# Causal self- and cross-attention followed by modulated, folded feed-forward layers with normalisation

A Trainium2 kernel in raw Bass, and a series of changes to it. Each change is traced through the code, then its result is given.

The kernel runs three phases: `attention_phase` over the 8 batch items, `fusion_phase`, which builds folded layer weights, and `ffn_phase` over 4 blocks of 512 rows. In the attention phase the four compute engines walk the event list of `schedule`, while `sync` issues the loads: `tensor` fills PSUM banks with projections, scores and transposes, `vector` puts negated row maxima into `nmax`, `scalar` takes the exponentials, and `gpsimd` splits inputs into high and low parts. One iteration joins the cross-attention of item b (`cross`) with the self-attention of the next item (`nxt`) and the first projections of the one after it (`proj`). `Plan` assigns each product a bank, and `Banks` orders its use through `wait_free`, `wait_full` and `wait_drained`. Other buffers are ordered by counted semaphores of their own, such as `nmax` under `s_max`, or by these bank waits.

## The inputs

The reference program's inputs, by name, type and shape:

~~~text
x: float32 [8, 256, 512]
ctx_512: float32 [8, 256, 128]
L0_attn_Wq: float32 [512, 512]
L0_attn_Wk: float32 [512, 128]
L0_attn_Wv: float32 [512, 128]
L0_attn_Wo: float32 [512, 512]
L0_xattn_Wq: float32 [512, 512]
L0_xattn_Wkv_expand: float32 [1024, 128]
L0_xattn_Wout: float32 [512, 512]
L0_ffn_amp_w: float32 [512, 512]
L0_ffn_amp_b: float32 [512]
L0_ffn_ph_w: float32 [512, 512]
L0_ffn_ph_b: float32 [512]
L0_ffn_ent_w: float32 [2, 512, 2048]
L0_ffn_ent_b: float32 [2, 2048]
L0_ffn_ent_pw: float32 [2, 2048, 512]
L0_ffn_ent_pb: float32 [2, 512]
L0_ffn_path_w: float32 [2, 2, 512, 512]
L0_ffn_path_b: float32 [2, 2, 512]
L0_ffn_phase: float32 [2, 2, 512]
L0_ffn_ln3_g: float32 [2, 512]
L0_ffn_ln3_b: float32 [2, 512]
L0_ffn_ln4_g: float32 [2, 512]
L0_ffn_ln4_b: float32 [2, 512]
~~~

## The kernel

This version passes the check below. Parts that the changes do not touch are left out, as marked.

~~~python
from contextlib import ExitStack
import concourse.bass as bass
from concourse import mybir
F32 = mybir.dt.float32
F32R = mybir.dt.float32r
BF16 = mybir.dt.bfloat16
ALU = mybir.AluOpType
ACT = mybir.ActivationFunctionType
AX = mybir.AxisListType
P = 128
B, S, D = 8, 256, 512
L = 128
NH, HD = 16, 32
NKV = 4
KT = D // P
TT = S // P
HG = P // HD
NG = NH // HG
EW = 4 * D
ET = EW // P
NL, NP = 2, 2
BT = 4
NB = B * S // (BT * P)
EPS = 1e-5
SCALE = HD ** -0.5
MASKED = -1e30
SQRT_HALF = 0.5 ** 0.5
PI = 3.141592653589793
MOD_LINKS = 8
KV = NKV * HD
OFF_K = 0
OFF_V = OFF_K + KT * KV
OFF_Q = OFF_V + KT * KV
OFF_CKV = OFF_Q + KT * D
OFF_WO = OFF_CKV + 2 * D
OFF_CQ = OFF_WO + KT * D
OFF_COUT = OFF_CQ + KT * D
W_ATT = OFF_COUT + KT * D
OFF_AMP, OFF_PH = 0, KT * D
OFF_ENT = [2 * KT * D, 4 * KT * D]
OFF_PATH = [3 * KT * D, 5 * KT * D]
W_FFN = 6 * KT * D
class Plan:
    def __init__(self, full, drained, s_hi=None):
        self.full, self.drained = full + [s_hi], drained + [None]
        self.base = [1] * len(self.full)
# ... lines 47 to 49 left out
        self.ring = 0
    def after(self, it=0):
        p = Plan(self.full[:-1], self.drained[:-1], self.full[-1])
        p.base = [b + it * n + c for b, n, c in zip(self.base, self.per, self.count)]
        p.ring = self.ring
        return p
# ... lines 56 to 63 left out
    def bank(self, name):
        return self.at[name][0]
# ... lines 66 to 72 left out
class Banks:
    def __init__(self, eng, plan, it):
        self.eng, self.plan, self.it = eng, plan, it
    def wait_free(self, name):
        self.eng.wait_ge(self.plan.drained[self.plan.bank(name)], self.plan.value(self.it, name) - 1)
    def wait_full(self, name):
        self.eng.wait_ge(self.plan.full[self.plan.bank(name)], self.plan.value(self.it, name))
    def wait_hi(self, name):
        self.wait_full(("hi", name))
    def wait_drained(self, name):
        self.eng.wait_ge(self.plan.drained[self.plan.bank(name)], self.plan.value(self.it, name))
    def filled(self, name, ins):
        ins.then_inc(self.plan.full[self.plan.bank(name)], 1)
    def drain(self, name, ins):
        ins.then_inc(self.plan.drained[self.plan.bank(name)], 1)
def groups_of(cross, nxt):
    return (list(range(NG)) if cross else []) + (list(range(NG, 2 * NG)) if nxt else [])
def schedule(cross, nxt, proj):
    n = len(groups_of(cross, nxt))
    ev = []
    if cross:
        ev += [("ck", 0), ("ck", 1), ("wo", 0), ("wo", 1)]
    if nxt:
        ev += [("sv", 0), ("sv", 1)]
    if cross:
        ev += [("x1t", 0)]
    if nxt:
        ev += [("sq", 1)]
    if cross:
        ev += [("x1t", 1)]
    if nxt:
        ev += [("sq", 2)]
    if cross:
        ev += [("cq", 0), ("cq", 1)]
    for i in range(n + 2):
        ev.append(("step", i))
        if i == 0 and cross:
            ev += [("cq", 2), ("cq", 3), ("ck", 2), ("ck", 3)] + [("cv", t) for t in range(TT)]
        if i == 0 and nxt:
            ev.append(("sq", 3))
        if i == 0 and not cross:
            ev.append(("weights", 0))
        if i == 1 and not cross:
            ev.append(("weights", 1))
        if i == n - 2 and cross and nxt:
            ev.append(("wout", 0))
        if i == n - 1 and cross and nxt:
            ev.append(("wout", 1))
        if i == n and proj:
            ev.append(("sk", 0))
    if cross and not nxt:
        ev += [("wout", 0), ("wout", 1)]
    if proj:
        ev.append(("sq", 0))
    return ev
N_RING = 5
T_BANKS, O_BANK = (5, 6), 7
SPLIT = ("sk", "sq", "ck", "x1t", "cq")
def attention_plan(plan, cross, nxt, proj):
    def ring(name):
        plan.take(name, plan.ring % N_RING)
        plan.ring += 1
# ... lines 135 to 150 left out
    return plan
def wait_alone(eng, sem, value, s_passed):
    eng.wait_ge(sem, value)
    eng.sem_inc(s_passed, 1)
def split_products(t, out, lhs, rhs, kts, first=True, last=True):
    for n, k in enumerate(kts):
        for m, (a, b) in enumerate(((0, 0), (0, 1), (1, 0))):
# ... lines 158 to 160 left out
def build(nc, A):
    with ExitStack() as whole:
        def sem(name):
            return whole.enter_context(nc.semaphore(name))
        def sb(ctx, name, shape, dt=F32):
            return ctx.enter_context(nc.sbuf_tensor(name, shape, dt))
        banks = [whole.enter_context(nc.psum_tensor(f"bank{i}", [P, 512], F32)) for i in range(8)]
# ... lines 168 to 172 left out
        with ExitStack() as ctx:
            W = sb(ctx, "w_ffn", [P, 2, W_FFN], F32R)
# ... lines 175 to 180 left out
def attention_phase(nc, ctx, sb, sem, A, banks, x2, ident, s_const, s_passed):
    W = sb(ctx, "w_att", [P, 2, W_ATT], F32R)
# ... lines 183 to 192 left out
    PW = S // 2 + S
    RING = 2 * HG
# ... lines 195 to 226 left out
    PRO = [("sk", 0), ("sq", 0)]
# ... lines 228 to 231 left out
    FIRST, LOOP, SECOND_LAST, LAST = (0, 1, 1), (1, 1, 1), (1, 1, 0), (1, 0, 0)
# ... lines 233 to 241 left out
    def every_iteration(eng, body):
# ... lines 243 to 246 left out
        body(B - 1, plan_7, *LAST)
    def group_number(b, groups, i):
        return b * (2 * NG) + (NG + groups[i] + 1)
    x2f = x2[:, :, :].rearrange("p t d -> p (t d)")
# ... lines 251 to 261 left out
    KEYS, QUERIES, VALUES = 1, 1 + KT, 2 + KT
    LOTS = [(0, KEYS), (KEYS, VALUES), (VALUES, VALUES + 6), (VALUES + 6, len(pieces))]
    with nc.Block() as block:
        @block.sync
        def _(q):
# ... lines 267 to 286 left out
            load("x", 0)
            def next_loads(b, last):
                wait_alone(q, s_cs, b + 1, s_passed)
                load("ctx", b + 1)
                if not last:
                    wait_alone(q, s_xs, b + 2, s_passed)
                    load("xT", b + 2)
                wait_alone(q, s_norm, b * (2 * TT) + 2 * TT, s_passed)
                load("x", b + 1)
            with q.Fori(0, B - 2) as b:
# ... lines 297 to 299 left out
        def _(g):
            plan_pro.begin(g)
            g.memset(ident[:, :], 0.0).then_inc(s_const, 1)
            g.memset(ident16[:, :], 0.0).then_inc(s_const, 1)
            g.memset(mask16[:, :, :], 0.0).then_inc(s_const, 1)
            g.memset(half[:, :], -0.5).then_inc(s_const, 1)
            g.wait_ge(s_const, 4)
# ... lines 307 to 311 left out
            def split(hi, lo, raw, s_h, s_l, n):
                g.tensor_scalar(hi, raw, 1.0, 1.0, ALU.mult, ALU.mult).then_inc(s_h, 1)
                g.wait_ge(s_h, n)
                g.tensor_tensor(lo, raw, hi.bitcast(F32), ALU.subtract).then_inc(s_l, 1)
            def split_x(b):
                wait_alone(g, s_xT, b * 16 + 16, s_passed)
                split(xT[:, 0, :, :], xT[:, 1, :, :], xT_raw[:, :, :], s_xh, s_xs, b)
            def split_ctx(b):
                wait_alone(g, s_ctx, b * 16 + 16, s_passed)
                split(ctxT[:, 0, :], ctxT[:, 1, :], ctx_raw[:, :], s_ch, s_cs, b + 1)
            def body(b, plan, cross, nxt, proj):
                k = Banks(g, plan, b)
                groups = groups_of(cross, nxt)
                def copies(i):
                    n = group_number(b, groups, i)
                    wait_alone(g, s_rden, n, s_passed)
                    src = rden[:, i % 2, :, :].rearrange("p (j o) t -> p t j o", o=1).broadcast_to([P, TT, HG, HD])
                    g.tensor_scalar(rwide[:, i % 2, :, :].rearrange("p t (j d) -> p t j d", j=HG), src, 1.0, 1.0, ALU.mult, ALU.mult).then_inc(s_wide, 1)
                def split_output(i):
                    k.wait_drained(("O", i))
                    g.sem_inc(s_passed, 1)
                    oT = oT_cross if groups[i] < NG else oT_self
                    t = groups[i] % NG
                    split(oT[:, 0, t, :], oT[:, 1, t, :], o32[:, i % 2, :], s_oh, s_os, group_number(b, groups, i))
                def rstd_of(ai, i):
                    n = b * (2 * TT) + (ai * TT + i + 1)
                    wait_alone(g, s_agg, n, s_passed)
                    g.tensor_scalar(rstd[:, i, 0:1], mv[:, i, 1:2], EPS, None, ALU.add).then_inc(s_var, 1)
                    g.wait_ge(s_var, n)
                    g.tensor_tensor(rstd[:, i, 1:2], rstd[:, i, 0:1], half[:, :], ALU.pow).then_inc(s_rstd, 1)
                for kind, i in schedule(cross, nxt, proj):
                    if kind == "wo":
                        rstd_of(0, i)
                    elif kind == "wout":
                        rstd_of(1, i)
                    elif kind == "step":
                        if 1 <= i <= len(groups):
                            copies(i - 1)
                        if i >= 2:
                            split_output(i - 2)
                    elif (kind, i) == ("sq", KT - 1) and proj:
                        k.wait_full((kind, i))
                        split_x(b + 2)
                        if not cross:
                            split_ctx(0)
                    elif (kind, i) == ("cv", TT - 1) and nxt:
                        k.wait_full((kind, i))
                        split_ctx(b + 1)
            every_iteration(g, body)
        @block.scalar
        def _(s):
            def weights(lot):
                for n, off, raw in pieces[slice(*lot)]:
                    s.wait_ge(s_wraw[n], 16)
# ... lines 366 to 396 left out
            projection(k, "sq", 0)
            def body(b, plan, cross, nxt, proj):
                k = Banks(s, plan, b)
                groups = groups_of(cross, nxt)
                def step(i):
                    if 1 <= i <= len(groups):
                        k.wait_full(("T", i - 1, 0))
                        k.drain(("T", i - 1, 0), s.activation(probT[:, ((i - 1) % 2) * HG, :], banks[plan.bank(("T", i - 1, 0))][:, 0:PW], ACT.Copy))
                    if i >= len(groups):
                        return
                    for j in range(HG):
                        slot = (i % 2) * HG + j
                        s.wait_ge(s_max, b * (2 * NG * HG) + (NG + groups[i]) * HG + j + 1)
                        bank = banks[plan.bank(("S", i, j))]
                        s.activation(prob[:, slot, 0:P], bank[:, 0:P], ACT.Exp, bias=nmax[:, slot, 0:1], accum_out=den[:, i % 2, j, 0:1])
                        k.drain(("S", i, j), s.activation(prob[:, slot, P:PW], bank[:, P:PW], ACT.Exp, bias=nmax[:, slot, 1:2],
                                                          accum_out=den[:, i % 2, j, 1:2]))
                for kind, i in schedule(cross, nxt, proj):
                    if kind == "step":
                        step(i)
                    elif kind == "weights":
                        weights(LOTS[2 + i])
                    else:
                        projection(k, kind, i)
            every_iteration(s, body)
        @block.vector
        def _(v):
            def weights(lot):
                for i in range(*lot):
                    _, off, raw = pieces[i]
# ... lines 427 to 452 left out
            def body(b, plan, cross, nxt, proj):
                k = Banks(v, plan, b)
                groups = groups_of(cross, nxt)
                def maxima(i, j):
                    slot = (i % 2) * HG + j
                    k.wait_full(("S", i, j))
                    bank = banks[plan.bank(("S", i, j))]
                    v.tensor_reduce(nmax[:, slot, 0:1], bank[:, 0:P], AX.X, ALU.max, negate=True)
                    v.tensor_reduce(nmax[:, slot, 1:2], bank[:, P:PW], AX.X, ALU.max, negate=True).then_inc(s_max, 1)
                def probT_tile(i, j):
                    k.wait_full(("T", i, j))
                    k.drain(("T", i, j), v.tensor_copy(probT[:, (i % 2) * HG + j, :], banks[plan.bank(("T", i, j))][:, 0:PW]))
                def reciprocals(i):
                    k.wait_drained(("S", i, HG - 1))
                    v.reciprocal(rden[:, i % 2, :, :], den[:, i % 2, :, :]).then_inc(s_rden, 1)
                def output(i):
# ... lines 469 to 471 left out
                    v.tensor_copy(rT[:, i % 2, :], bank[:, S:2 * S]).then_inc(s_rT, 1)
                    v.wait_ge(s_rT, n)
                    if i >= 2:
                        v.wait_ge(s_os, n - 2)
                    k.drain(("O", i), v.tensor_tensor(o32[:, i % 2, :], bank[:, 0:S], rT[:, i % 2, :], ALU.mult))
                def step(i):
                    n = len(groups)
                    if i < n:
                        maxima(i, 0)
                    if 1 <= i <= n:
                        probT_tile(i - 1, 1)
                    if i < n:
                        for j in range(1, HG):
                            maxima(i, j)
                    if 1 <= i <= n:
                        reciprocals(i - 1)
                    if i >= 2:
                        output(i - 2)
                    if 1 <= i <= n:
                        probT_tile(i - 1, 2)
                        probT_tile(i - 1, 3)
                def add_and_measure(ai, i):
# ... lines 494 to 497 left out
                    else:
                        v.wait_ge(s_norm, b * (2 * TT) + (i + 1))
                    k.drain(name, v.tensor_tensor(xres[:, i, :], banks[plan.bank(name)][:, :], xres[:, i, :], ALU.add))
                    k.wait_drained(name)
                    v.bn_stats(stats[:, i, :], xres[:, i, :]).then_inc(s_bn, 1)
                    wait_alone(v, s_bn, n, s_passed)
                    v.bn_aggr(mv[:, i, :], stats[:, i, :]).then_inc(s_agg, 1)
                def normalise(ai, i, out):
                    v.wait_ge(s_rstd, b * (2 * TT) + (ai * TT + i + 1))
                    v.tensor_scalar(out, xres[:, i, :], mv[:, i, 0:1], rstd[:, i, 1:2], ALU.subtract, ALU.mult).then_inc(s_norm, 1)
                ready = None
                for kind, i in schedule(cross, nxt, proj):
# ... lines 510 to 525 left out
            every_iteration(v, body)
            v.wait_ge(s_norm, B * 2 * TT)
        @block.tensor
        def _(t):
# ... lines 530 to 553 left out
            t.wait_ge(s_wlo, KEYS)
            projection(k, "sk", 0)
            t.wait_ge(s_wlo, QUERIES)
            projection(k, "sq", 0)
            t.wait_ge(s_wlo, VALUES)
            t.wait_ge(s_const, 7)
            def body(b, plan, cross, nxt, proj):
                k = Banks(t, plan, b)
                groups = groups_of(cross, nxt)
                def scores(i):
                    g = groups[i] % NG
                    qT, kT = (cqT, lambda h: ckT[:, h, g, :]) if groups[i] < NG else (sqT, lambda h: skT[:, h, :])
                    if groups[i] < NG:
                        k.wait_drained(("cq", g))
                        k.wait_drained(("ck", g))
                    elif g > 0:
                        k.wait_drained(("sq", g))
                    bank = [banks[plan.bank(("S", i, j))] for j in range(HG)]
                    for j in range(HG):
                        k.wait_free(("S", i, j))
                        diag = bank[j][:, :].rearrange("p (a b c) -> p a b c", a=2, b=2)[:, :, 0, :]
                        t.matmul(diag, ident16[:, :], mask16[:, :, :], start=True, stop=False, skip_group_check=True)
                    for qt in range(TT):
                        for m, (x, y) in enumerate(((0, 0), (0, 1), (1, 0))):
                            for j in range(HG):
                                rows = slice(HD * j, HD * (j + 1))
                                ins = t.matmul(bank[j][:, P * qt:P * qt + P * (qt + 1)], qT[rows, x, g, qt * P:(qt + 1) * P],
                                               kT(y)[rows, 0:P * (qt + 1)], start=False, stop=qt == TT - 1 and m == 2, skip_group_check=True)
                                if qt == TT - 1 and m == 2:
                                    k.filled(("S", i, j), ins)
                def transposes(i, j):
                    k.wait_drained(("S", i, j))
                    k.wait_free(("T", i, j))
                    bank = banks[plan.bank(("T", i, j))]
                    for c in range(3):
                        ins = t.transpose(bank[:, c * P:(c + 1) * P], prob[:, (i % 2) * HG + j, c * P:(c + 1) * P], ident[:, :])
                    k.filled(("T", i, j), ins)
                def outputs(i):
                    g = groups[i] % NG
                    k.wait_free(("O", i))
                    bank = banks[O_BANK]
                    for j in range(HG):
                        k.wait_drained(("T", i, j))
                    for kt in range(2):
                        for j in range(HG):
                            v_ = cv[:, kt, HD * (HG * g + j):HD * (HG * g + j + 1)] if groups[i] < NG else sv[:, kt, HD * j:HD * (j + 1)]
                            t.matmul(bank[HD * j:HD * (j + 1), kt * P:S], v_, probT[:, (i % 2) * HG + j, kt * S:S + kt * P],
                                     start=kt == 0, stop=kt == 1, skip_group_check=True)
                    t.wait_ge(s_wide, group_number(b, groups, i))
                    for qt in range(TT):
                        ins = t.transpose(bank[:, S + qt * P:S + (qt + 1) * P], rwide[:, i % 2, qt, :], ident[:, :])
                    k.filled(("O", i), ins)
                def project_out(ai, i):
                    name, off, oT = ((("wo", i), OFF_WO, oT_self), (("wout", i), OFF_COUT, oT_cross))[ai]
                    k.wait_free(name)
                    for c in range(KT):
                        if i == 0:
                            t.wait_ge(s_os, b * (2 * NG) + (ai * NG + c + 1))
                        ins = split_products(t, banks[plan.bank(name)][:, :], lambda h, c: oT[:, h, c, i * P:(i + 1) * P],
                                             lambda h, c: weight(off, h, c, 0, D), [c], first=c == 0, last=c == KT - 1)
                    k.filled(name, ins)
                for kind, i in schedule(cross, nxt, proj):
# ... lines 616 to 630 left out
                    elif kind == "x1t":
                        t.wait_ge(s_norm, b * (2 * TT) + (i + 1))
                        k.wait_free((kind, i))
                        for c in range(KT):
                            ins = t.transpose(banks[plan.bank((kind, i))][:, c * P:(c + 1) * P], xres[:, i, c * P:(c + 1) * P], ident[:, :])
                        k.filled((kind, i), ins)
                    elif kind != "weights":
# ... lines 638 to 642 left out
                        if (kind, i) == ("cq", 0):
                            for u in range(TT):
                                k.wait_drained(("x1t", u))
                        projection(k, kind, i)
            every_iteration(t, body)
def fusion_phase(nc, ctx, sb, sem, A, banks, W, bias, x2, xT, ident, s_passed):
    R, HR = 4, 2
# ... lines 650 to 656 left out
    NM = NP * KT
# ... lines 658 to 680 left out
    MOD_BANKS = (KT + 1, KT + 2)
    layers = W[:, :, 2 * KT * D:].rearrange("p h (l z c) -> p h l z c", l=NL, z=2)
    gates = W[:, :, 0:2 * KT * D].rearrange("p h (l c) -> p h l c", l=2)
    SUM_LINKS = 3 + 3 * KT
    AUX = 2 * KT
    FIN = 3 * KT
    AHEAD = {s_lo.name: R, s_prod.name: R, s_tile.name: 1, s_acc.name: 1, s_t32.name: 1}
    ahead = lambda s_: AHEAD[s_.name]
    def own(k):
        return slice(k * P, (k + 1) * P)
    with nc.Block() as block:
        @block.sync
        def _(q):
            q.dma_start(mod[:, :], A["phase"]).then_inc(s_phase, 16)
            with q.Fori(0, NL) as l:
                def load(kt):
                    wait_alone(q, s_lo, l * ET + (kt + 1 - R + ahead(s_lo)), s_passed)
                    wait_alone(q, s_prod, l * ET + (kt + 1 - R + ahead(s_prod)), s_passed)
                    q.dma_start(raw[:, kt % R, 0, :], A["ent_wT"][l, kt * P:(kt + 1) * P, :]).then_inc(s_raw[kt % R], 16)
                    q.dma_start(raw[:, kt % R, 1, :], A["ent_pw"][l, kt * P:(kt + 1) * P, :]).then_inc(s_raw[kt % R], 16)
                def load_aux(n):
                    if n < 2:
                        wait_alone(q, s_t32, l * KT + ahead(s_t32), s_passed)
                    elif n - 2 < KT:
                        wait_alone(q, s_wlo, l * (2 * KT) + (n - 1), s_passed)
                    else:
                        wait_alone(q, s_t32, l * KT + (n - 1 - KT + ahead(s_t32)), s_passed)
                    if n < KT:
                        q.dma_start(aux[:, n % 2, 0, :], A["gate_w"][l, n * P:(n + 1) * P, :]).then_inc(s_aux[n % 2], 16)
                    else:
                        k = n - KT
                        q.dma_start(aux[:, n % 2, :, :], A["path_w"][l, :, k * P:(k + 1) * P, :].rearrange("w p d -> p w d")).then_inc(s_aux[n % 2], 16)
                for kt in range(R):
                    load(kt)
                q.dma_start(eb[:, :], A["ent_b"][l]).then_inc(s_eb, 16)
                load_aux(0)
                load_aux(1)
                wait_alone(q, drained[KT], l + 1, s_passed)
                q.dma_start(pbias[:, :, :], A["path_b"][l].partition_broadcast(P)).then_inc(s_small, 16)
                q.dma_start(ebias[:, :], A["ent_pb"][l].partition_broadcast(P)).then_inc(s_small, 16)
                for kt in range(R, ET):
                    load(kt)
                    if kt % 2 and (kt - R) // 2 + 2 < AUX:
                        load_aux((kt - R) // 2 + 2)
        @block.gpsimd
        def _(g):
            for s_, n in ((s_lo, R), (s_prod, R), (s_tile, 1), (s_acc, 1), (s_t32, 1), (drained[KT], 1)):
                for _ in range(n):
                    g.sem_inc(s_, 1)
            for s_ in full:
                g.sem_inc(s_, 1)
            g.memset(ones[:, :], 1.0).then_inc(s_ones, 1)
            with g.Fori(0, NL) as l:
                for kt in range(ET):
                    if kt == 0:
                        g.wait_ge(s_eb, l * 16 + 16)
                        g.wait_ge(full[KT], l + 1)
                    else:
                        g.wait_ge(s_acc, l * (ET - 1) + (kt - 1 + ahead(s_acc)))
                    wait_alone(g, s_raw[kt % R], l * (32 * ET // R) + 32 * (kt // R + 1), s_passed)
                    out = acc if kt == 0 else prod
                    g.tensor_scalar(out[:, :], raw[:, kt % R, 1, :], eb[:, kt:kt + 1], 1.0, ALU.mult, ALU.mult).then_inc(s_prod, 1)
                    g.wait_ge(s_prod, l * ET + (kt + 1 + ahead(s_prod)))
                    if kt >= 1:
                        g.tensor_tensor(acc[:, :], acc[:, :], prod[:, :], ALU.add).then_inc(s_acc, 1)
        @block.scalar
        def _(s):
            s.preload_act_table_set("silu_and_others")
            for i in range(BT):
                s.wait_ge(s_xt, i + 1)
                s.activation(xT[:, 0, :, i * P:(i + 1) * P], banks[i][:, :].rearrange("p (k s) -> p k s", k=KT), ACT.Copy).then_inc(s_xhi, 1)
            s.wait_ge(s_mod, MOD_LINKS - 1)
            s.activation(mod[:, :], mod[:, :], ACT.Sin).then_inc(s_sin, 1)
            with s.Fori(0, NL) as l:
                def finished(z, k):
                    if z:
                        s.wait_ge(s_t32, l * KT + (k + 1 + ahead(s_t32)))
                    else:
                        s.wait_ge(full[k], l + 2)
                    s.activation(layers[:, 0, l, z, k * D:(k + 1) * D], t32[:, k % 2, :] if z else banks[k][:, :], ACT.Copy).then_inc(s_whi, 1)
                for kt in range(ET):
                    s.wait_ge(s_raw[kt % R], l * (32 * ET // R) + 32 * (kt // R + 1))
                    if kt == HR - 1:
                        s.wait_ge(full[KT - 1], l + 1)
                    else:
                        s.wait_ge(s_tile, l * (ET - 1) + (max(kt - HR + 1, 0) + ahead(s_tile)))
                    s.activation(tile[:, kt % HR, 0, :, :], raw[:, kt % R, :, :], ACT.Copy).then_inc(s_hi, 1)
                    if kt in (1, 3, 5, 7):
                        n = kt // 2
                        s.wait_ge(s_aux[n % 2], l * (16 * AUX // 2) + 16 * (n // 2 + 1))
                        s.activation(gates[:, 0, l, n * D:(n + 1) * D], aux[:, n % 2, 0, :], ACT.Copy).then_inc(s_whi, 1)
                    if kt in (10, 12, 14):
                        finished(1, (kt - 10) // 2)
                finished(1, KT - 1)
                for m in range(KT):
                    finished(0, m)
        @block.vector
        def _(v):
# ... lines 779 to 783 left out
            for i in range(BT):
# ... lines 785 to 787 left out
                if i == 0:
                    M = 1.5 * 2 ** 23
# ... lines 790 to 799 left out
            with v.Fori(0, NL) as l:
                def spread():
                    col = mod[:, :].rearrange("p (l c o) -> p l c o", l=NL, o=1)[:, l, :, :].broadcast_to([P, NM, P])
                    v.wait_ge(s_wlo, l * (2 * KT) + 1)
                    one = ident[:, :].rearrange("p (o j) -> p o j", o=1).broadcast_to([P, NM, P])
                    v.tensor_tensor(diag[:, :, :], one, col, ALU.mult).then_inc(s_diag, 1)
                def path_bias():
                    v.wait_ge(s_small, l * 32 + 32)
# ... lines 808 to 850 left out
        def _(t):
            for i in range(BT):
                for c in range(KT):
                    ins = t.transpose(banks[i][:, c * P:(c + 1) * P], x2[:, i, c * P:(c + 1) * P], ident[:, :])
                ins.then_inc(s_xt, 1)
            with t.Fori(0, NL) as l:
                for kt in range(ET):
                    t.wait_ge(s_lo, l * ET + (kt + 1 + ahead(s_lo)))
                    for m in range(KT):
                        if kt == 0:
                            t.wait_ge(drained[m], l + 1)
                        ins = split_products(t, banks[m][:, :], lambda h, c: tile[:, kt % HR, h, 0, m * P:(m + 1) * P],
                                             lambda h, c: tile[:, kt % HR, h, 1, :], [0], first=kt == 0, last=kt == ET - 1)
                        if kt == 0:
                            t.matmul(banks[m][:, own(m)], ident[:, :], ident[:, :], start=False, stop=False, skip_group_check=True)
                        if kt == ET - 1:
                            ins.then_inc(full[m], 1)
                    if kt < ET - 1:
                        ins.then_inc(s_tile, 1)
                    if kt == 5:
                        t.wait_ge(s_ones, 1)
                        t.wait_ge(s_diag, l + 1)
                        t.wait_ge(s_t32, l * KT + ahead(s_t32))
                        for w in range(NP):
                            ins = t.matmul(banks[MOD_BANKS[w]][:, :], ones[:, :], diag[:, w * KT:(w + 1) * KT, :], start=True, stop=True)
                        ins.then_inc(s_mfull, 1)
                t.wait_ge(s_acc, l * (ET - 1) + (ET - 1 + ahead(s_acc)))
                t.wait_ge(drained[KT], l + 1)
                t.matmul(banks[KT][:, :], ones[:, :], acc[:, :], start=True, stop=True).then_inc(full[KT], 1)
def ffn_order(last):
    UN = 2 * NL * BT
# ... lines 882 to 890 left out
def ffn_phase(nc, ctx, sb, sem, A, banks, W, bias, x2, xT, ident, s_passed):
    BS = BT * P
    UN = 2 * NL * BT
# ... lines 894 to 898 left out
    HT = 4
# ... lines 900 to 902 left out
    NCOL = 2 * KT + 2 * (2 * NL - 1) * KT
# ... lines 904 to 918 left out
    s_norm = sem("s3_norm")
    s_hhi, s_hlo = sem("s3_hhi"), sem("s3_hlo")
    s_res = sem("s3_res")
    s_g, s_sum = sem("s3_g"), sem("s3_sum")
    s_fin = sem("s3_fin")
    s_out = sem("s3_out")
    full = [sem(f"s3_full{i}") for i in range(8)]
    drained = [sem(f"s3_drained{i}") for i in range(8)]
    LN = UN + BT
    plan_pro = Plan(full, drained)
    def ring(plan, names):
        for name in names:
            plan.take(name, plan.ring % 8)
            plan.ring += 1
        return plan
    ring(plan_pro, [(w, m) for m in range(KT) for w in ("ph", "amp")])
    plan_body = ring(plan_pro.after(), ffn_order(False)).loop()
    assert plan_body.ring % 8 == plan_pro.ring % 8
    plan_last = ring(plan_body.after(NB - 2), ffn_order(True))
    def every_block(eng, body):
        with eng.Fori(0, NB - 1) as b:
            body(b, plan_body, False)
        body(NB - 1, plan_last, True)
# ... lines 942 to 947 left out
    with nc.Block() as block:
        @block.sync
        def _(q):
            q.dma_start(xb[:, :, :], x2[:, BT:2 * BT, :]).then_inc(s_xb, 16)
            q.dma_start(cols[:, :], A["cols"]).then_inc(s_cols, 16)
            q.dma_start(lng[:, :], A["ln_g"].partition_broadcast(P)).then_inc(s_ln, 16)
            q.dma_start(lnb[:, :], A["ln_b"].partition_broadcast(P)).then_inc(s_ln, 16)
            out = A["out"].rearrange("b (t p) d -> (b t) p d", p=P)
            blocks = x2[:, :, :].rearrange("p (b t) d -> p b t d", t=BT)
            def body(b, plan, load):
                if load:
                    Banks(q, plan, b).wait_full(("xt", BT - 1))
                    q.sem_inc(s_passed, 1)
                    q.dma_start(xb[:, :, :], blocks[:, b + 2, :, :]).then_inc(s_xb, 16)
                for i in range(BT):
                    wait_alone(q, s_fin, b * BT + (i + 1), s_passed)
                    q.dma_start(out[b * BT + i], y[:, i, :]).then_inc(s_out, 16)
            with q.Fori(0, NB - 2) as b:
                body(b, plan_body, True)
            body(NB - 2, plan_body, False)
            body(NB - 1, plan_last, False)
            q.wait_ge(s_out, 16 * NB * BT + 1)
        @block.gpsimd
        def _(g):
            g.memset(nhalf[:, :], -0.5).then_inc(s_c, 1)
            g.memset(angles[:, 0:1], PI / 2).then_inc(s_c, 1)
            g.memset(angles[:, 1:2], -0.25).then_inc(s_c, 1)
            plan_pro.begin(g)
            g.sem_inc(s_out, 1)
            g.wait_ge(s_c, 4)
            g.wait_ge(s_ln, 32)
            def body(b, plan, last):
                def rstd_of(n):
                    i = (n - 1) % BT
                    m = b * LN + n
                    wait_alone(g, s_agg, m, s_passed)
                    g.tensor_scalar(rstd[:, i, 0:1], mv[:, i, 1:2], EPS, None, ALU.add).then_inc(s_var, 1)
                    g.wait_ge(s_var, m)
                    g.tensor_tensor(rstd[:, i, 1:2], rstd[:, i, 0:1], nhalf[:, :], ALU.pow).then_inc(s_rstd, 1)
                def lo(u):
                    i = u % BT
                    g.wait_ge(s_hhi, b * (UN - BT) + (u + 1))
                    g.tensor_tensor(hT[:, 1, :, i * P:(i + 1) * P], ht[:, u % HT, :, :],
                                    hT[:, 0, :, i * P:(i + 1) * P].bitcast(F32), ALU.subtract).then_inc(s_hlo, 1)
                def residual(i):
                    x = x2[:, b * BT + i, :]
                    g.tensor_tensor(x, x, lnb[:, :], ALU.add).then_inc(s_res, 1)
                spare = (0, 1, UN - 2, UN - 1)
                for u in range(UN):
                    if 2 <= u < UN - BT + 2:
                        lo(u - 2)
                    rstd_of(u + 1)
                    if u in spare:
                        residual(spare.index(u))
                for i in range(BT):
                    rstd_of(UN + i + 1)
            every_block(g, body)
        @block.scalar
        def _(s):
            s.wait_ge(s_c, 4)
            s.wait_ge(s_cols, 16)
            def x2T_hi(k, i):
                k.wait_full(("xt", i))
                bank = banks[k.plan.bank(("xt", i))][:, :].rearrange("p (k s) -> p k s", k=KT)
                s.activation(xT[:, 0, :, i * P:(i + 1) * P], bank, ACT.Copy).then_inc(s_hi, 1)
# ... lines 1013 to 1027 left out
            gates(Banks(s, plan_pro, 0), 0)
            def body(b, plan, last):
                k = Banks(s, plan, b)
                def hT_of(u):
                    k.wait_full(("tr", u))
                    if u >= HT:
                        s.wait_ge(s_hlo, b * (UN - BT) + (u - HT + 1))
                    bank = banks[plan.bank(("tr", u))]
                    for c in range(KT):
                        ins = s.activation(ht[:, u % HT, c, :], bank[:, c * P:(c + 1) * P], ACT.Identity,
                                           bias=shift(u // BT, c), scale=gain(u // BT, c))
                    k.drain(("tr", u), ins)
                    k.wait_drained(("tr", u))
                    i = u % BT
                    s.activation(hT[:, 0, :, i * P:(i + 1) * P], ht[:, u % HT, :, :], ACT.Copy).then_inc(s_hhi, 1)
                for kind, n in ffn_order(last):
                    if kind == "tr":
                        hT_of(n)
                    elif kind == "xt":
                        x2T_hi(k, n)
                if not last:
                    gates(k, b + 1)
            every_block(s, body)
        @block.vector
        def _(v):
            v.wait_ge(s_cols, 16)
            v.tensor_scalar(half_ampb[:, :], cols[:, 0:KT], 0.5, None, ALU.mult).then_inc(s_c, 1)
            def x2T_lo(k, i, n):
                v.wait_ge(s_hi, n)
                bank = banks[k.plan.bank(("xt", i))][:, :].rearrange("p (k s) -> p k s", k=KT)
                k.drain(("xt", i), v.tensor_tensor(xT[:, 1, :, i * P:(i + 1) * P], bank, xT[:, 0, :, i * P:(i + 1) * P].bitcast(F32), ALU.subtract))
            def h0(k, block, m):
                n = block * KT + (m + 1)
                k.wait_drained(("amp", m))
                v.wait_ge(s_sin, n)
                v.scalar_tensor_tensor(wave[:, m % 2, :], amp[:, m % 2, :], 1.0, wave[:, m % 2, :], ALU.add, ALU.mult).then_inc(s_h0, 1)
                v.wait_ge(s_h0hi, n)
                v.scalar_tensor_tensor(hT[:, 1, m, :], wave[:, m % 2, :], SQRT_HALF, hT[:, 0, m, :].bitcast(F32), ALU.mult, ALU.subtract).then_inc(s_h0lo, 1)
            k = Banks(v, plan_pro, 0)
            for m in range(KT):
                h0(k, 0, m)
            def body(b, plan, last):
                k = Banks(v, plan, b)
                def statistics(i, n):
                    v.bn_stats(stats[:, i, :], y[:, i, :]).then_inc(s_bn, 1)
                    wait_alone(v, s_bn, b * LN + n, s_passed)
                    v.bn_aggr(mv[:, i, :], stats[:, i, :]).then_inc(s_agg, 1)
                def normalise(i, n, s_done):
                    v.wait_ge(s_rstd, b * LN + n)
                    v.tensor_scalar(y[:, i, :], y[:, i, :], mv[:, i, 0:1], rstd[:, i, 1:2], ALU.subtract, ALU.mult).then_inc(s_done, 1)
                def unit(u):
                    s_, i = divmod(u, BT)
                    k.wait_full(("mm", u))
                    if s_ == 0:
                        v.wait_ge(s_out, b * (16 * BT) + 1)
                    k.drain(("mm", u), v.tensor_tensor(y[:, i, :], banks[plan.bank(("mm", u))][:, :], bias[:, s_, :], ALU.add))
                    if u >= 1:
                        normalise((u - 1) % BT, u, s_norm)
                    k.wait_drained(("mm", u))
                    statistics(i, u + 1)
                def finish(i):
                    n = b * BT + (i + 1)
                    v.wait_ge(s_norm, b * UN + (UN - BT + i + 1))
                    v.tensor_tensor(y[:, i, :], y[:, i, :], lng[:, :], ALU.mult).then_inc(s_g, 1)
                    v.wait_ge(s_g, n)
                    v.wait_ge(s_res, n)
                    v.tensor_tensor(y[:, i, :], y[:, i, :], x2[:, b * BT + i, :], ALU.add).then_inc(s_sum, 1)
                    v.wait_ge(s_sum, n)
                    statistics(i, UN + i + 1)
                for kind, n in ffn_order(last):
                    if kind == "mm":
                        unit(n)
                    elif kind == "xt":
                        x2T_lo(k, n, b * BT + (n + 1))
                normalise(BT - 1, UN, s_norm)
                for i in range(BT):
                    finish(i)
                    if i >= 1:
                        normalise(i - 1, UN + i, s_fin)
                    if not last:
                        h0(k, b + 1, i)
                normalise(BT - 1, UN + BT, s_fin)
            every_block(v, body)
        @block.tensor
        def _(t):
            def x2T(k, i):
                k.wait_free(("xt", i))
                for c in range(KT):
                    ins = t.transpose(banks[k.plan.bank(("xt", i))][:, c * P:(c + 1) * P], xb[:, i, c * P:(c + 1) * P], ident[:, :])
                k.filled(("xt", i), ins)
            def gate(k, name, m):
# ... lines 1119 to 1124 left out
            for m in range(KT):
                gate(k, "ph", m)
                gate(k, "amp", m)
            def body(b, plan, last):
                k = Banks(t, plan, b)
                def mm(u, cs):
                    s_, i = divmod(u, BT)
                    off = (OFF_ENT, OFF_PATH)[s_ % 2][s_ // 2]
                    if cs[0] == 0:
                        k.wait_free(("mm", u))
                    ins = split_products(t, banks[plan.bank(("mm", u))][:, :], lambda h, c: hT[:, h, c, i * P:(i + 1) * P],
                                         lambda h, c: W[:, h, off + c * D:off + (c + 1) * D], cs, first=cs[0] == 0, last=cs[-1] == KT - 1)
                    if cs[-1] == KT - 1:
                        k.filled(("mm", u), ins)
                def transpose_norm(u):
                    t.wait_ge(s_norm, b * UN + (u + 1))
                    k.wait_free(("tr", u))
                    for c in range(KT):
                        ins = t.transpose(banks[plan.bank(("tr", u))][:, c * P:(c + 1) * P], y[:, u % BT, c * P:(c + 1) * P], ident[:, :])
                    k.filled(("tr", u), ins)
                for c in range(KT):
                    t.wait_ge(s_h0lo, b * KT + (c + 1))
                    for u in (0, 1):
                        mm(u, [c])
                for kind, n in ffn_order(last):
                    if kind == "mm" and n >= 2:
                        if n >= BT:
                            t.wait_ge(s_hlo, b * (UN - BT) + (n - BT + 1))
                        mm(n, list(range(KT // 2)))
                        if n == 2 and not last:
                            t.wait_ge(s_xb, b * 16 + 16)
                            for i in range(BT):
                                x2T(k, i)
                        if n - 2 < UN - BT:
                            transpose_norm(n - 2)
                        mm(n, list(range(KT // 2, KT)))
                    elif kind in ("ph", "amp"):
                        if (kind, n) == ("ph", 0):
                            for i in range(BT):
                                k.wait_drained(("xt", i))
                        gate(k, kind, n)
# ... lines 1166 to 1198 left out
def kernel(**inputs):
# ... lines 1200 to 1203 left out
    A = {n: nc.dram_tensor(f"in_{n}", v.shape, mybir.dt.from_np(v.dtype), kind="ExternalInput").ap() for n, v in arrays.items()}
    A["out"] = nc.dram_tensor("out", (B, S, D), F32, kind="ExternalOutput").ap()
# ... lines 1206 to 1209 left out
~~~

## The check

Each version is built for the chip and then run in the instruction-level simulator with its race detector on. The run must end, and the outputs must be finite and agree with the reference within bounds. A version can fail by a data race (a PSUM bank conflict among them), a semaphore race, a deadlock, NaN or inf, wrong values, a read of memory that it has not written, or a refusal by the build. The simulator fills memory that was never written with NaN and refuses most reads of bytes that still belong to an earlier tile.

## Change 1, to the kernel above

~~~diff
--- before.py
+++ after.py
@@ -349,7 +349,7 @@
                             copies(i - 1)
                         if i >= 2:
                             split_output(i - 2)
-                    elif (kind, i) == ("sq", KT - 1) and proj:
+                    elif (kind, i) == (("sv", TT - 1) if cross else ("sq", KT - 1)) and proj:
                         k.wait_full((kind, i))
                         split_x(b + 2)
                         if not cross:
~~~

In iterations with `cross`, the edit makes `gpsimd` run `split_x(b + 2)` at the event `("sv", TT - 1)` instead of `("sq", KT - 1)`. Two things are to be checked: whether every `sv` and `sq` product that reads the current `xT` has finished before `split_x` overwrites it, and whether the wait on `s_xT` at the new position leaves every engine able to proceed.

In an iteration with `cross`, `nxt` and `proj`, `schedule` emits `("sv", 0), ("sv", 1)`, then `("x1t", 0)`, `("sq", 1)`, `("x1t", 1)`, `("sq", 2)`, and `("sq", 3)` only after step 0. The Trainium skill's TensorE page says that matmuls complete in program order, so `k.wait_full(("sv", 1))` proves the `sv` products done and nothing issued behind them. After its wait on `s_xT`, `split_x(b + 2)` runs `g.tensor_scalar(hi, raw, ...)` into `xT[:, 0, :, :]`. The matmuls of `("sq", 1)` to `("sq", 3)` still read that tensor, and `gpsimd` waits for none of them. The write to `xT` races with the reads of `("sq", 1)`.

The wait `s_xT` at `(b + 2) * 16 + 16` needs `load("xT", b + 2)`. `sync` issues it after `s_cs` reaches `b + 1` and `s_xs` reaches `b + 2`, which `split_ctx(b)` and `split_x(b + 1)` of the preceding iteration supply. Between the old and new positions `gpsimd` does only `split_ctx(b + 1)`, which lifts `s_cs` to `b + 2`, so the load does not depend on what `gpsimd` now does later. What remains is queries of the current item computed from a later item's input.

Verdict: it fails with a data race.

Result: the version failed with a data race.

~~~text
RaceCondition: Single-core race (core 0)
WRITE(xT) without proper synchronization with prior op READ(xT) which is PE instruction #369, but this WRITE is only synchronized with PE instructions through #362.
Prior Instruction I-2578 :  PE Matmult out=[dt.float32@bank2_set:[[512, 128], [1, 256]]] in=[dt.float32r@xT_set:[[2048, 128], [1, 256]], dt.float32r@w_att_set+11392:[[20480, 128], [1, 128]]] start_tensor_calc=False stop_tensor_calc=False tile_size=(128, 128) tile_position=(0, 0) 
[cut]
~~~

## Change 2, to the kernel above

~~~diff
--- before.py
+++ after.py
@@ -89,37 +89,20 @@
     return (list(range(NG)) if cross else []) + (list(range(NG, 2 * NG)) if nxt else [])
 def schedule(cross, nxt, proj):
     n = len(groups_of(cross, nxt))
-    ev = []
     if cross:
-        ev += [("ck", 0), ("ck", 1), ("wo", 0), ("wo", 1)]
-    if nxt:
-        ev += [("sv", 0), ("sv", 1)]
-    if cross:
-        ev += [("x1t", 0)]
-    if nxt:
-        ev += [("sq", 1)]
-    if cross:
-        ev += [("x1t", 1)]
-    if nxt:
-        ev += [("sq", 2)]
-    if cross:
-        ev += [("cq", 0), ("cq", 1)]
+        ev = [("ck", 0), ("ck", 1), ("wo", 0), ("wo", 1)] + ([("sq", 1)] if nxt else []) + [("ck", 2), ("x1t", 0)]
+        ev += ([("sq", 2), ("sv", 0)] if nxt else []) + [("x1t", 1)] + ([("sv", 1)] if nxt else []) + [("ck", 3), ("cq", 0), ("cq", 1)]
+        after = {0: [("cq", 2)], 1: [("cq", 3), ("cv", 0), ("cv", 1)]}
+        if nxt:
+            after[0] += [("sq", 3)]
+            after[6], after[7] = [("wout", 0)], [("wout", 1)]
+    else:
+        ev = [("sv", 0), ("sv", 1), ("sq", 1), ("sq", 2)]
+        after = {0: [("sq", 3), ("weights", 0)], 1: [("weights", 1)]}
+    if proj:
+        after[n] = [("sk", 0)]
     for i in range(n + 2):
-        ev.append(("step", i))
-        if i == 0 and cross:
-            ev += [("cq", 2), ("cq", 3), ("ck", 2), ("ck", 3)] + [("cv", t) for t in range(TT)]
-        if i == 0 and nxt:
-            ev.append(("sq", 3))
-        if i == 0 and not cross:
-            ev.append(("weights", 0))
-        if i == 1 and not cross:
-            ev.append(("weights", 1))
-        if i == n - 2 and cross and nxt:
-            ev.append(("wout", 0))
-        if i == n - 1 and cross and nxt:
-            ev.append(("wout", 1))
-        if i == n and proj:
-            ev.append(("sk", 0))
+        ev += [("step", i)] + after.get(i, [])
     if cross and not nxt:
         ev += [("wout", 0), ("wout", 1)]
     if proj:
@@ -349,7 +332,7 @@
                             copies(i - 1)
                         if i >= 2:
                             split_output(i - 2)
-                    elif (kind, i) == ("sq", KT - 1) and proj:
+                    elif (kind, i) == (("sv", TT - 1) if cross else ("sq", KT - 1)) and proj:
                         k.wait_full((kind, i))
                         split_x(b + 2)
                         if not cross:
@@ -478,6 +461,7 @@
                     n = len(groups)
                     if i < n:
                         maxima(i, 0)
+                        maxima(i, 1)
                     if 1 <= i <= n:
                         probT_tile(i - 1, 1)
                     if i < n:
~~~

The edit reorders the events of `schedule`, ties `split_x(b + 2)` to the last `sv` product in iterations with `cross`, and adds a `maxima(i, 1)` call before `probT_tile(i - 1, 1)`. Two things are to be checked: whether `s_max` rises exactly once per head as `scalar` counts it, and whether all readers of the current `xT` in the new order finish before `split_x` overwrites it.

In step 0 of `FIRST`, `vector` runs `maxima(0, 0)` and `maxima(0, 1)`, skips `probT_tile`, and then the unchanged `for j in range(1, HG)` calls `maxima(0, 1)` again. Both calls write slot 1 of `nmax`. Between them stands only `k.wait_full(("S", 0, 1))`, a count of `tensor` that is already reached; `vector` does not wait there on its own `s_max`. The Trainium skill's VectorE page states that the drain between two Vector instructions is no data-visibility fence, so the second write to `nmax` is unordered against the first.

The two writes carry equal maxima unless the bank is refilled between them, but the count harms a chip too. `s_max` gains 5 per group. The third increment, which `scalar` awaits for head 2, comes from the repeat of head 1, before slot 2 is written.

With `cross` and `nxt`, the new order emits `("sv", 1)`, `("ck", 3)`, `("cq", 0)`, `("cq", 1)`, step 0, `("cq", 2)` and only then `("sq", 3)`. `split_x` tied to `("sv", 1)` can overwrite `xT` ahead of that reader. This second fault needs `cross`, and `FIRST` has none, so the `nmax` race is met first.

Verdict: it fails with a data race.

Result: the version failed with a data race.

~~~text
RaceCondition: Single-core race (core 0)
WRITE(nmax) without proper synchronization with prior op WRITE(nmax) which is DVE instruction #14, but this WRITE is only synchronized with DVE instructions through #10.
Prior Instruction I-1104 : DVE TensorReduce wait:S[s1_full0]>=4 out=[dt.float32@nmax_set+2:[[16, 128], [1, 1]]] in=[dt.float32@bank0_set:[[512, 128], [1, 128]]] op=AluOpType.max axis=AxisListType.X negate=True 
Current Instruction I-1107 : DVE TensorReduce wait:S[s1_full0]>=4 out=[dt.float32@nmax_set+2:[[16, 128], [1, 1]]] in=[dt.float32@bank0_set:[[512, 128], [1, 128]]] op=AluOpType.max axis=AxisListType.X negate=True 
~~~

## Change 3, to the kernel above

~~~diff
--- before.py
+++ after.py
@@ -89,37 +89,20 @@
     return (list(range(NG)) if cross else []) + (list(range(NG, 2 * NG)) if nxt else [])
 def schedule(cross, nxt, proj):
     n = len(groups_of(cross, nxt))
-    ev = []
     if cross:
-        ev += [("ck", 0), ("ck", 1), ("wo", 0), ("wo", 1)]
-    if nxt:
-        ev += [("sv", 0), ("sv", 1)]
-    if cross:
-        ev += [("x1t", 0)]
-    if nxt:
-        ev += [("sq", 1)]
-    if cross:
-        ev += [("x1t", 1)]
-    if nxt:
-        ev += [("sq", 2)]
-    if cross:
-        ev += [("cq", 0), ("cq", 1)]
+        ev = [("ck", 0), ("ck", 1), ("wo", 0), ("wo", 1)] + ([("sq", 1)] if nxt else []) + [("ck", 2), ("x1t", 0)]
+        ev += ([("sq", 2), ("sv", 0)] if nxt else []) + [("x1t", 1)] + ([("sv", 1)] if nxt else []) + [("ck", 3), ("cq", 0), ("cq", 1)]
+        after = {0: [("cq", 2)], 1: [("cq", 3), ("cv", 0), ("cv", 1)]}
+        if nxt:
+            after[0] += [("sq", 3)]
+            after[6], after[7] = [("wout", 0)], [("wout", 1)]
+    else:
+        ev = [("sv", 0), ("sv", 1), ("sq", 1), ("sq", 2)]
+        after = {0: [("sq", 3), ("weights", 0)], 1: [("weights", 1)]}
+    if proj:
+        after[n] = [("sk", 0)]
     for i in range(n + 2):
-        ev.append(("step", i))
-        if i == 0 and cross:
-            ev += [("cq", 2), ("cq", 3), ("ck", 2), ("ck", 3)] + [("cv", t) for t in range(TT)]
-        if i == 0 and nxt:
-            ev.append(("sq", 3))
-        if i == 0 and not cross:
-            ev.append(("weights", 0))
-        if i == 1 and not cross:
-            ev.append(("weights", 1))
-        if i == n - 2 and cross and nxt:
-            ev.append(("wout", 0))
-        if i == n - 1 and cross and nxt:
-            ev.append(("wout", 1))
-        if i == n and proj:
-            ev.append(("sk", 0))
+        ev += [("step", i)] + after.get(i, [])
     if cross and not nxt:
         ev += [("wout", 0), ("wout", 1)]
     if proj:
@@ -339,6 +322,8 @@
                     g.tensor_scalar(rstd[:, i, 0:1], mv[:, i, 1:2], EPS, None, ALU.add).then_inc(s_var, 1)
                     g.wait_ge(s_var, n)
                     g.tensor_tensor(rstd[:, i, 1:2], rstd[:, i, 0:1], half[:, :], ALU.pow).then_inc(s_rstd, 1)
+                last_of_x = [(kind, i) for kind, i in schedule(cross, nxt, proj) if kind == "sv" or kind == "sq" and i > 0][-1:]
+                last_of_x = last_of_x[0] if last_of_x else None
                 for kind, i in schedule(cross, nxt, proj):
                     if kind == "wo":
                         rstd_of(0, i)
@@ -478,10 +463,11 @@
                     n = len(groups)
                     if i < n:
                         maxima(i, 0)
+                        maxima(i, 1)
                     if 1 <= i <= n:
                         probT_tile(i - 1, 1)
                     if i < n:
-                        for j in range(1, HG):
+                        for j in range(2, HG):
                             maxima(i, j)
                     if 1 <= i <= n:
                         reciprocals(i - 1)
@@ -560,27 +546,30 @@
             def body(b, plan, cross, nxt, proj):
                 k = Banks(t, plan, b)
                 groups = groups_of(cross, nxt)
+                def query_tile(bank, qT, kT, g, qt, heads):
+                    for x, y in ((0, 0), (0, 1), (1, 0)):
+                        last = []
+                        for j in heads:
+                            rows = slice(HD * j, HD * (j + 1))
+                            last.append(t.matmul(bank[j][:, P * qt:P * qt + P * (qt + 1)], qT[rows, x, g, qt * P:(qt + 1) * P],
+                                                 kT(y)[rows, 0:P * (qt + 1)], start=False, stop=qt == TT - 1 and (x, y) == (1, 0), skip_group_check=True))
+                    return last
                 def scores(i):
                     g = groups[i] % NG
                     qT, kT = (cqT, lambda h: ckT[:, h, g, :]) if groups[i] < NG else (sqT, lambda h: skT[:, h, :])
-                    if groups[i] < NG:
-                        k.wait_drained(("cq", g))
-                        k.wait_drained(("ck", g))
-                    elif g > 0:
-                        k.wait_drained(("sq", g))
+                    own = [plan.bank(("S", i, j)) for j in range(HG - 1)]
+                    for name in ([("cq", g), ("ck", g)] if groups[i] < NG else [("sq", g)] if g > 0 else []):
+                        if plan.bank(name) not in own:
+                            k.wait_drained(name)
                     bank = [banks[plan.bank(("S", i, j))] for j in range(HG)]
-                    for j in range(HG):
-                        k.wait_free(("S", i, j))
-                        diag = bank[j][:, :].rearrange("p (a b c) -> p a b c", a=2, b=2)[:, :, 0, :]
-                        t.matmul(diag, ident16[:, :], mask16[:, :, :], start=True, stop=False, skip_group_check=True)
-                    for qt in range(TT):
-                        for m, (x, y) in enumerate(((0, 0), (0, 1), (1, 0))):
-                            for j in range(HG):
-                                rows = slice(HD * j, HD * (j + 1))
-                                ins = t.matmul(bank[j][:, P * qt:P * qt + P * (qt + 1)], qT[rows, x, g, qt * P:(qt + 1) * P],
-                                               kT(y)[rows, 0:P * (qt + 1)], start=False, stop=qt == TT - 1 and m == 2, skip_group_check=True)
-                                if qt == TT - 1 and m == 2:
-                                    k.filled(("S", i, j), ins)
+                    for heads in (range(HG - 1), [HG - 1]):
+                        for j in heads:
+                            k.wait_free(("S", i, j))
+                            diag = bank[j][:, :].rearrange("p (a b c) -> p a b c", a=2, b=2)[:, :, 0, :]
+                            t.matmul(diag, ident16[:, :], mask16[:, :, :], start=True, stop=False, skip_group_check=True)
+                        query_tile(bank, qT, kT, g, 0, heads)
+                    for j, ins in enumerate(query_tile(bank, qT, kT, g, 1, range(HG))):
+                        k.filled(("S", i, j), ins)
                 def transposes(i, j):
                     k.wait_drained(("S", i, j))
                     k.wait_free(("T", i, j))
@@ -594,6 +583,9 @@
                     bank = banks[O_BANK]
                     for j in range(HG):
                         k.wait_drained(("T", i, j))
+                    if g == 0:
+                        for kt in range(TT):
+                            k.wait_drained(("cv" if groups[i] < NG else "sv", kt))
                     for kt in range(2):
                         for j in range(HG):
                             v_ = cv[:, kt, HD * (HG * g + j):HD * (HG * g + j + 1)] if groups[i] < NG else sv[:, kt, HD * j:HD * (j + 1)]
~~~

The edit reorders `schedule`, moves `maxima(i, 1)` earlier, splits the score matmuls into head lots, skips waits for banks in `own`, and adds `cv`/`sv` waits in `outputs`. Two things are to be checked: whether `scores` reads `cqT`, `ckT` and `sqT` only after they are written where a wait is skipped, and whether `split_x` and `split_ctx` overwrite `xT` and `ctxT` only after their last readers.

`own` holds the banks of `("S", i, 0)` to `("S", i, 2)`. For a product in one of them, the skipped `wait_drained` would ask for that product's `value`. `k.wait_free(("S", i, j))` runs on all three banks before the first `query_tile` and asks for the later occupant's `value` minus 1, which is no smaller. The mask matmul in between reads only `ident16` and `mask16`. The fourth bank, waited for after the first lot, is not in `own`. The events precede their steps: all `ck`, `cq` 0 and 1 before step 0, `("cq", 2)` after step 0, `("cq", 3)` after step 1, `("sq", 3)` after step 0. The `cqT`, `ckT` and `sqT` reads are therefore ordered. With `cv` moved behind step 1, `outputs` for `g == 0` now waits itself for both `cv` or `sv` products, and `tensor` takes the later groups after it.

`split_x` still follows `("sq", KT - 1)`, and in both orders `sv` 0, `sv` 1, `sq` 1 and `sq` 2 stand before it. `split_ctx` follows `("cv", 1)`, behind `("ck", 3)` and `("cv", 0)`. Matmuls complete in program order by the Trainium skill's TensorE page, so each `wait_full` covers all earlier readers. `maxima` runs once per head, 0, 1, then `range(2, HG)`, giving four `s_max` increments.

Verdict: it passes the check.

Result: the version passed the check.
